# A change to a kernel

A Trainium2 kernel in Tile. Each change is traced through the code before it is run; then its result is given, and at the end why.

## The inputs

The reference program's inputs, by name, type and shape:

~~~text
x: float32 [12500, 16]
src: int32 [412500]
dst: int32 [412500]
edge_attr_8: float32 [412500, 8]
edge_weight: float32 [412500]
node_vec1: float32 [12500, 1]
L0_gnn_W_msg_tp: float32 [16, 8, 16]
L0_gnn_W_msg_lin: float32 [16, 16]
L0_gnn_W_upd_tp: float32 [16, 16, 16]
L0_gnn_W_upd_lin: float32 [16, 16]
L1_gnn_weight_matrix: float32 [8, 16, 16]
L1_gnn_bias: float32 [16]
L2_gnn_node_enc_w0: float32 [16, 64]
L2_gnn_node_enc_b0: float32 [64]
L2_gnn_node_enc_w1: float32 [64, 64]
L2_gnn_node_enc_b1: float32 [64]
L2_gnn_node_enc_g: float32 [64]
L2_gnn_node_enc_beta: float32 [64]
L2_gnn_edge_enc_w0: float32 [8, 64]
L2_gnn_edge_enc_b0: float32 [64]
L2_gnn_edge_enc_w1: float32 [64, 64]
L2_gnn_edge_enc_b1: float32 [64]
L2_gnn_edge_enc_g: float32 [64]
L2_gnn_edge_enc_beta: float32 [64]
L2_gnn_edge_blk_w0: float32 [2, 192, 64]
L2_gnn_edge_blk_b0: float32 [2, 64]
L2_gnn_edge_blk_w1: float32 [2, 64, 64]
L2_gnn_edge_blk_b1: float32 [2, 64]
L2_gnn_edge_blk_g: float32 [2, 64]
L2_gnn_edge_blk_beta: float32 [2, 64]
L2_gnn_node_blk_w0: float32 [2, 128, 64]
L2_gnn_node_blk_b0: float32 [2, 64]
L2_gnn_node_blk_w1: float32 [2, 64, 64]
L2_gnn_node_blk_b1: float32 [2, 64]
L2_gnn_node_blk_g: float32 [2, 64]
L2_gnn_node_blk_beta: float32 [2, 64]
L2_gnn_dec_w0: float32 [64, 64]
L2_gnn_dec_b0: float32 [64]
L2_gnn_dec_w1: float32 [64, 16]
L2_gnn_dec_b1: float32 [16]
L3_gnn_W1: float32 [32, 16]
L3_gnn_b1: float32 [32]
L3_gnn_W2: float32 [16, 32]
L3_gnn_b2: float32 [16]
~~~

## The kernel

This version passes the check below. Parts that the changes do not touch are left out, as marked.

~~~python
import math
from contextlib import ExitStack, contextmanager
import concourse.bass as bass
import concourse.tile as tile
from concourse import bass_isa, mybir
from concourse.bass import ds
from concourse.bass_types import dram_disjoint_views
from concourse.masks import make_identity
from concourse._compat import with_exitstack
F32 = mybir.dt.float32
BF16 = mybir.dt.bfloat16
I32 = mybir.dt.int32
# ... lines 13 to 16 left out
P = 128
# ... lines 18 to 32 left out
PG = 7
SG = 49
PARTS = [(0, 16), (16, 16), (32, TO)]
LAG = 5
# ... lines 37 to 40 left out
def tile_gnn(ctx: ExitStack, tc: tile.TileContext, a: dict, out: bass.AP):
    nc = tc.nc
    v, sc, pe, gp, sp = nc.vector, nc.scalar, nc.tensor, nc.gpsimd, nc.sync
# ... lines 44 to 50 left out
    consts = ctx.enter_context(tc.tile_pool(name="consts", bufs=1))
# ... lines 52 to 54 left out
    def banks(**bufs):
        with tc.tile_pool(name="psum", bufs=1, space=bass.MemoryType.PSUM) as pool:
# ... lines 57 to 60 left out
    def bank(tag):
        pool, bufs = now[0]
        return pool.tile([P, 512], F32, name=tag, bufs=bufs[tag])
    ident = consts.tile([P, P], F32, name="ident")
    make_identity(nc, ident)
    iota_row = consts.tile([P, P], F32, name="iota_row")
    gp.iota(iota_row, pattern=[[1, P]], base=0, channel_multiplier=0,
            allow_small_or_imprecise_dtypes=True)
    spare_row = consts.tile([P, 1], F32, name="spare_row")
    gp.iota(spare_row, pattern=[[0, 1]], base=NP, channel_multiplier=1,
            allow_small_or_imprecise_dtypes=True)
    earlier = consts.tile([P, P], F32, name="earlier")
# ... lines 73 to 75 left out
    iota_bf = consts.tile([P, P], BF16, name="iota_bf")
    v.tensor_copy(iota_bf, iota_row)
    iota_col = consts.tile([P, 1], F32, name="iota_col")
    gp.iota(iota_col, pattern=[[0, 1]], base=0, channel_multiplier=1, allow_small_or_imprecise_dtypes=True)
    minus_col = consts.tile([P, 1], F32, name="minus_col")
    v.tensor_scalar(minus_col, iota_col, -1.0, None, op0=ALU.mult)
    one_col = consts.tile([P, 1], F32, name="one_col")
    v.memset(one_col, 1.0)
    ones_r = consts.tile([P, P], BF16, name="ones_r")
    v.memset(ones_r, 0.0)
    v.memset(ones_r[0:3, :], 1.0)
    sel16 = consts.tile([P, 16], F32, name="sel16")
# ... lines 88 to 90 left out
    ones3 = consts.tile([3, P], BF16, name="ones3")
# ... lines 92 to 94 left out
    def load_w(name, src, rows, cols):
        t = consts.tile([rows, cols], F32, name=name)
        sp.dma_start(t, src)
        return t
    def load_b(name, src, n):
        t = consts.tile([P, n], F32, name=name)
        sp.dma_start(t, row_bc(src, n))
        return t
    def center(t, n):
        m = consts.tile([t.shape[0], 1], F32, name="row_mean", bufs=2)
# ... lines 105 to 107 left out
    def pair_diag(name, src, centered):
        d = consts.tile([P, P], F32, name=name)
        two = consts.tile([P, 64], F32, name=name + "_2")
# ... lines 111 to 118 left out
    def bias_rows(name, src, centered):
        b = consts.tile([3, 64], F32, name=name + "_f")
# ... lines 121 to 123 left out
        part = consts.tile([3, 3, 64], BF16, name=name + "_p")
        back = consts.tile([3, 64], F32, name=name + "_b")
        acc = consts.tile([3, 64], F32, name=name + "_a")
        for k in range(3):
            v.tensor_copy(part[:, k, :], b)
            v.tensor_copy(back, part[:, k, :])
            v.tensor_sub(b, b, back)
            if k == 0:
                v.tensor_scalar(acc, back, ident[0:3, 0:1], None, op0=ALU.mult)
            else:
                v.scalar_tensor_tensor(acc, back, ident[0:3, k:k + 1], acc, op0=ALU.mult, op1=ALU.add)
        r = consts.tile([P, 8, 64], BF16, name=name)
        v.memset(r, 0.0)
        v.tensor_copy(r[0:3], acc[:, None, :].to_broadcast([3, 8, 64]))
        return r.rearrange("p t f -> p (t f)")
    def rsqrt(y, s, n, pool, scale, eps):
        t = pool.tile([P, n], F32, name="rs_t")
        v.tensor_scalar(s, s, scale, eps, op0=ALU.mult, op1=ALU.add)
        v.tensor_single_scalar(t.bitcast(I32), s.bitcast(I32), 1, op=ALU.arith_shift_right)
        v.tensor_scalar(y.bitcast(I32), t.bitcast(I32), -1.0, float(RSQRT_SEED), op0=ALU.mult, op1=ALU.add)
        v.tensor_scalar(s, s, -0.5, None, op0=ALU.mult)
        for _ in range(3):
            v.tensor_mul(t, y, y)
            v.tensor_mul(t, t, s)
            v.scalar_tensor_tensor(y, t, 1.5, y, op0=ALU.add, op1=ALU.mult)
    def bc_last(t, n):
        return t[:, :, None].to_broadcast([t.shape[0], t.shape[1], n])
    def bc_mid(t, m):
        return t[:, None, :].to_broadcast([t.shape[0], m, t.shape[1]])
    wmsg = load_w("wmsg", a["L0_gnn_W_msg_tp"].rearrange("i j h -> i (j h)"), 16, 128)
    v.tensor_scalar(wmsg, wmsg, 1.0 / math.sqrt(16 * 8), None, op0=ALU.mult)
    wmsg_hj = consts.tile([16, 128], F32, name="wmsg_hj")
    v.tensor_copy(wmsg_hj.rearrange("i (h j) -> i h j", h=16), wmsg.rearrange("i (j h) -> i h j", j=8))
    wml = load_w("wml", a["L0_gnn_W_msg_lin"], 16, 16)
    v.tensor_scalar(wml, wml, 0.25, None, op0=ALU.mult)
    wupd = load_w("wupd", a["L0_gnn_W_upd_tp"].rearrange("i h k -> i (h k)"), 16, 256)
    v.tensor_scalar(wupd, wupd, 1.0 / 16.0, None, op0=ALU.mult)
    wul = load_w("wul", a["L0_gnn_W_upd_lin"], 16, 16)
    v.tensor_scalar(wul, wul, 0.25, None, op0=ALU.mult)
    w1t = load_w("w1t", a["L1_w_iao"], 16, 128)
    w1c = consts.tile([P, 16], F32, name="w1c")
    for j in range(8):
        sp.dma_start(w1c[16 * j:16 * j + 16, :], a["L1_w_iao"][:, 16 * j:16 * j + 16])
    b1_l1 = load_b("b1_l1", a["L1_gnn_bias"], 16)
    p2 = "L2_gnn_"
    ne_w0 = load_w("ne_w0", a[p2 + "node_enc_w0"], 16, 64)
    ne_b0 = load_b("ne_b0", a[p2 + "node_enc_b0"], 64)
    ne_w1 = load_w("ne_w1", a[p2 + "node_enc_w1"], 64, 64)
    center(ne_w1, 64)
    ne_b1 = load_b("ne_b1", a[p2 + "node_enc_b1"], 64)
    center(ne_b1, 64)
    ne_g = load_b("ne_g", a[p2 + "node_enc_g"], 64)
    ne_be = load_b("ne_be", a[p2 + "node_enc_beta"], 64)
    ee_w0 = consts.tile([P, 8, 64], F32, name="ee_w0")
    v.memset(ee_w0, 0.0)
    for t in range(TS):
        sp.dma_start(ee_w0[8 * t:8 * t + 8, t % 8, :], a[p2 + "edge_enc_w0"])
    ee_w0 = ee_w0.rearrange("p t f -> p (t f)")
    ec_w0 = consts.tile([P, 8, 64], F32, name="ec_w0")
    v.memset(ec_w0, 0.0)
    for t in range(8):
        sp.dma_start(ec_w0[WORDS * t:WORDS * t + 8, t, :], a[p2 + "edge_enc_w0"])
        sp.dma_start(ec_w0[WORDS * t + W_ONE:WORDS * t + W_ONE + 1, t, :], row_bc(a[p2 + "edge_enc_b0"], 64, 1))
    ec_w0 = ec_w0.rearrange("p t f -> p (t f)")
    ee_b0 = bias_rows("ee_b0", a[p2 + "edge_enc_b0"], False)
    ee_w1 = pair_diag("ee_w1", a[p2 + "edge_enc_w1"], True)
    ee_b1 = bias_rows("ee_b1", a[p2 + "edge_enc_b1"], True)
    ee_g = load_b("ee_g", a[p2 + "edge_enc_g"], 64)
    ee_be = load_b("ee_be", a[p2 + "edge_enc_beta"], 64)
    def twice(name, src):
        t = consts.tile([P, 1], F32, name=name)
        for k in range(2):
            sp.dma_start(t[64 * k:64 * k + 64, :], bass.AP(tensor=src.tensor, offset=src.offset, ap=[[1, 64], [1, 1]]))
        return t
    ee_g2 = twice("ee_g2", a[p2 + "edge_enc_g"])
    ee_be2 = twice("ee_be2", a[p2 + "edge_enc_beta"])
    eb, nb = [], []
    for s in range(2):
        w0, f = a[p2 + "edge_blk_w0"][s], {}
        f["w0e"] = pair_diag(f"eb_w0e{s}", w0[0:64, :], False)
        f["w0sd"] = consts.tile([64, 128], F32, name=f"eb_w0sd{s}")
        sp.dma_start(f["w0sd"][:, 0:64], w0[64:128, :])
# ... lines 206 to 211 stand in the diff
        f["g2"] = twice(f"eb_g2{s}", a[p2 + "edge_blk_g"][s])
        eb.append(f)
        f = {}
        f["w0"] = load_w(f"nb_w0{s}", a[p2 + "node_blk_w0"][s], 128, 64)
        f["b0"] = load_b(f"nb_b0{s}", a[p2 + "node_blk_b0"][s], 64)
        f["w1"] = load_w(f"nb_w1{s}", a[p2 + "node_blk_w1"][s], 64, 64)
        center(f["w1"], 64)
        f["b1"] = load_b(f"nb_b1{s}", a[p2 + "node_blk_b1"][s], 64)
        center(f["b1"], 64)
        f["g"] = load_b(f"nb_g{s}", a[p2 + "node_blk_g"][s], 64)
        f["be"] = load_b(f"nb_be{s}", a[p2 + "node_blk_beta"][s], 64)
        nb.append(f)
    eb[0]["sum_be"], eb[1]["sum_be"] = consts.tile([P, 64], F32, name="sum_be"), eb[1]["be"]
    v.tensor_add(eb[0]["sum_be"], eb[0]["be"], ee_be)
    be0 = twice("eb_be2", a[p2 + "edge_blk_beta"][0])
    be_w0e = consts.tile([P, 64], F32, name="be_w0e")
    with banks(**usual):
        pb0 = bank("pa")
        pe.matmul(pb0[:, 0:64], lhsT=be0[0:64, :].to_broadcast([64, P]), rhs=eb[1]["w0e"][0:64, 0:64], start=True,
                  stop=True)
        v.tensor_copy(be_w0e, pb0[:, 0:64])
    dec_w0 = load_w("dec_w0", a[p2 + "dec_w0"], 64, 64)
    dec_b0 = load_b("dec_b0", a[p2 + "dec_b0"], 64)
    dec_w1 = load_w("dec_w1", a[p2 + "dec_w1"], 64, 16)
    dec_b1 = load_b("dec_b1", a[p2 + "dec_b1"], 16)
    gw1 = load_w("gw1", a["L3_w1_t"], 16, 32)
    gb1 = load_b("gb1", a["L3_gnn_b1"], 32)
    gw2 = load_w("gw2", a["L3_w2_t"], 32, 16)
    gb2 = load_b("gb2", a["L3_gnn_b2"], 16)
    t_msg = dram.tile([NP, 128], F32, name="t_msg")
    t_l1 = dram.tile([NP, 128], F32, name="t_l1")
    t_src = [dram.tile([NP, 64], F32, name=f"t_src{s}") for s in range(2)]
    t_dst = [dram.tile([NP, 64], F32, name=f"t_dst{s}") for s in range(2)]
    t_gc = [dram.tile([NP, 16], F32, name=f"t_gc{s}") for s in range(2)]
    g_l0 = [dram.tile([NP + P, 16], F32, name=f"g_l0{r}") for r in range(REP)]
    g_l1 = dram.tile([NP + P, 17], F32, name="g_l1")
    g_l2 = [dram.tile([NP + P, 64], F32, name=f"g_l2{s}") for s in range(2)]
    g_gc = [dram.tile([NP + P, 16], F32, name=f"g_gc{s}") for s in range(2)]
    e_keep = dram.tile([NB, P, TS * 64], F32, name="e_keep")
    cells = nc.dram_tensor("cells", [ND * RM + SG * TL * P, WORDS], F32).ap()
    t_h = dram.tile([NP, 16], F32, name="t_h")
    g_e = dram.tile([NP, 64], F32, name="g_e")
    e_feat = [dram.tile([ND // 2, P, TT * P], F32, name=f"e_feat{s}") for s in range(2)]
    t_node = dram.tile([NP, 64], F32, name="t_node")
    slot_lo = nc.dram_tensor("slot_lo", [ND, 2 * TT * P], U8).ap()
    t_acc = dram.tile([NP, 16], F32, name="t_acc")
    m_over = dram.tile([ND, P, TO * 16], F32, name="m_over")
    def rows(t):
        return t[0:NP, :].rearrange("(p c) d -> p c d", c=C)
    X = keep.tile([P, C, 16], F32, name="X")
    H = keep.tile([P, C, 16], F32, name="H")
    DIS = keep.tile([P, C], F32, name="DIS")
    sp.dma_start(X, a["x"].rearrange("(p c) d -> p c d", c=C))
    with tc.tile_pool(name="prep", bufs=1) as wk:
        zero = wk.tile([P, (C + 1) * 64], F32, name="zero")
        v.memset(zero, 0.0)
        for t in [*g_l0, g_l1, *g_l2, *g_gc, t_acc]:
            sp.dma_start(t.rearrange("(p c) d -> p (c d)", p=P), zero[:, :t.shape[0] // P * t.shape[1]])
    cells_i = keep.tile([1, 1], I32, name="cells_i")
    est_i = keep.tile([1, P], I32, name="est_i")
    tall = keep.tile([P, 2], F32, name="tall")
    deg = keep.tile([P, ND], F32, name="deg")
    cur = keep.tile([P, 1], F32, name="cur")
    def window_starts(wk):
        n = NB * TS
        di = wk.tile([P, n], I32, name="ws_di")
        sp.dma_start(di, a["dst"].rearrange("(p j) -> p j", p=P))
        v.tensor_single_scalar(di, di, 7, op=ALU.arith_shift_right)
        df = wk.tile([P, n], F32, name="ws_df")
        v.tensor_copy(df, di)
        est = wk.tile([P, P], F32, name="ws_est")
        part = wk.tile([P, P], F32, name="ws_part")
        hit = wk.tile([P, n], F32, name="ws_hit")
        at = wk.tile([P, 4], F32, name="ws_at")
        num = wk.tile([P, 4], F32, name="ws_num")
        v.memset(est, 0.0)
        for j in range(4):
            v.tensor_scalar(at[:, j:j + 1], df[:, 0:1], float(j), None, op0=ALU.add)
            v.tensor_scalar(hit, df, at[:, j:j + 1], None, op0=ALU.is_equal)
            v.tensor_reduce(num[:, j:j + 1], hit, AX.X, ALU.add)
# ... lines 292 to 300 left out
    def sort_edges():
        with tc.tile_pool(name="ws", bufs=1) as wk:
            window_starts(wk)
        with tc.tile_pool(name="so1", bufs=1) as one, tc.tile_pool(name="so", bufs=2) as ed, \
# ... lines 305 to 317 left out
            k["before"] = one.tile([P, TL, TL], F32, name="before")
# ... lines 319 to 328 left out
            acc = [bank("acc") for _ in range(4)]
            for b in acc:
                pe.matmul(b, lhsT=nought[:, 0:P], rhs=nought, start=True, stop=True, skip_group_check=True)
# ... lines 332 to 336 left out
            k["ps"] = bank("po")
            k["pc"] = bank("pc")
            v.tensor_copy(k["pc"][:, 0:P], iota_row)
            et = mybir.EngineType
            with tc.For_i(0, ND, SG) as i, tc.manual_schedule(engines={et.PE, et.DVE, et.Activation, et.SP}):
                ws = [Window(i, g, k, ed) for g in range(SG)]
                ws[0].load()
                for g in range(SG + LAG):
# ... lines 345 to 356 left out
                    old, new = at(LAG), at(0)
# ... lines 358 to 364 left out
                    for w in new:
# ... lines 366 to 372 left out
                    for w in new:
# ... lines 374 to 379 left out
                    for w in new:
# ... lines 381 to 408 left out
    class Window:
# ... lines 410 to 443 left out
        def count(self):
            ps = self.k["ps"]
            for o, w in (0, self.k["tri"]), (2 * P, self.k["ones_bf"]):
                for t in range(0, TL, 2):
                    n = min(2, TL - t)
                    pe.matmul(ps[:, o:o + n * P], lhsT=w, rhs=self.ohs[:, t:t + n, :].rearrange("p t s -> p (t s)"),
                              start=o + t == 0, stop=o > 0 and t == TL - 1, skip_group_check=True)
# ... lines 451 to 471 left out
            v.tensor_tensor(eq, eq, self.k["before"], ALU.mult)
# ... lines 473 to 518 left out
        def slot_rows(self):
            pt = bank("pl")
# ... lines 521 to 536 left out
        def gather(self, *chunks):
            for i in chunks:
                t0, k = CHUNKS[i]
                self.got[i] = pl = bank("pl")
                for t in range(k):
                    o = (t0 + t) % 16 * P
                    pe.matmul(pl[:, t * P:(t + 1) * P], lhsT=self.hots[t0 // 16][:, o:o + P], rhs=self.win, start=True,
                              stop=True, skip_group_check=True)
# ... lines 545 to 556 left out
        def message(self, i):
# ... lines 558 to 560 left out
            if t0 < TC:
                for q in range(4):
                    r = slice(CAP * q, CAP * (q + 1))
# ... lines 564 to 568 left out
        def to_sources(self, acc):
            for t in range(TC):
                o = t % 8 * 64
                pe.matmul(acc[t // 8][0:C, o:o + 64], lhsT=self.hot[:, t, :],
                          rhs=self.k["parted"][self.g % 2][:, t, :, :].rearrange("p q f -> p (q f)"),
                          start=False, stop=True, skip_group_check=True)
    def node_linear(src, win, w, wout, wk, take):
        k0 = min(4, 512 // wout)
        for c in range(0, C, k0):
            k = min(k0, C - c)
            pt = bank("pt")
# ... lines 580 to 583 left out
            po = bank("po")
# ... lines 585 to 588 left out
    def biased(dst, b, then=None):
        def take(c, k, ps):
            v.tensor_tensor(dst[:, c:c + k, :], ps, bc_mid(b, k), ALU.add)
            if then is not None:
                sc.activation(dst[:, c:c + k, :], dst[:, c:c + k, :], then)
# ... lines 594 to 617 left out
    class Adding:
        def __init__(self, tables, idx, vals, n, w, ed, first=0):
            self.tables, self.idx, self.vals, self.n, self.w, self.ed, self.first = tables, idx, vals, n, w, ed, first
        def compare(self):
# ... lines 622 to 624 left out
            same = self.same = ed.tile([P, n, P], F32, name="same")
            for t0 in range(0, n, 4):
                k = min(4, n - t0)
                pt = bank("pt")
# ... lines 629 to 643 left out
        def sums(self):
# ... lines 645 to 647 left out
            for t0 in range(0, n, m):
                k = min(m, n - t0)
                po = bank("po")
# ... lines 651 to 670 left out
    def run_blocks(body):
        with tc.tile_pool(name="ed", bufs=2) as ed:
            with tc.For_i(0, NB, 1) as i:
                body(Block(i, ed))
    class Block:
        def __init__(self, at, ed):
            self.at, self.ed = at, ed
        def tile(self, name, shape, dtype=F32, bufs=None):
            return self.ed.tile([P, *shape], dtype, name=name, bufs=bufs)
# ... lines 680 to 699 left out
        def pairs_to_features(self, name, x):
            xt = self.tile(name, [8, P], bufs=1)
            for hf in range(2):
                pt = bank("pt")
# ... lines 704 to 709 left out
        def linear(self, xt, w, bias):
            banks = []
            for hf in range(2):
                po = bank("po")
                pe.matmul(po, lhsT=ones3, rhs=bias[0:3, :], start=True, stop=False, skip_group_check=True)
                for j in range(4):
                    pe.matmul(po[:, j * P:(j + 1) * P], lhsT=xt[:, 4 * hf + j, :], rhs=w,
                              start=False, stop=j == 3, skip_group_check=True)
                banks.append(po)
            return banks
        def norm(self, banks, g):
# ... lines 721 to 727 left out
            for hf in range(2):
                o = slice(8 * hf, 8 * hf + 8)
# ... lines 730 to 752 left out
    def l2_block(s):
        def body(b):
# ... lines 755 to 758 left out
            if s == 0:
                ea = b.load("ea", ea_v, [TS * 8])
                pt = bank("pt")
# ... lines 762 to 765 left out
                for hf in range(2):
                    k = slice(64 * hf, 64 * hf + 64)
                    po = bank("po")
                    pe.matmul(po, lhsT=ones3, rhs=ee_b0[0:3, :], start=True, stop=False, skip_group_check=True)
                    pe.matmul(po, lhsT=eat[k, :], rhs=ee_w0[k, :], start=False, stop=True, skip_group_check=True)
# ... lines 771 to 778 left out
            for hf in range(2):
                o = slice(8 * hf, 8 * hf + 8)
                po = bank("po")
                for j in range(4):
                    pe.matmul(po[:, j * P:(j + 1) * P], lhsT=et[:, 4 * hf + j, :], rhs=f["w0e"], start=j == 0,
                              stop=j == 3, skip_group_check=True)
# ... lines 785 to 787 left out
            y = b.norm(b.linear(b.pairs_to_features("ht", hid), f["w1"], f["b1"]), f["g"])
            v.tensor_tensor(y, y, bc_mid(f["be"], TS), ALU.add)
# ... lines 790 to 809 left out
    def l1_table():
        with tc.tile_pool(name="n1t", bufs=1) as wk:
# ... lines 812 to 831 left out
    class Summed:
# ... lines 833 to 855 left out
        def gather(self, i):
            if i == 0:
                self.x = bank("po")
            t0, k = GROUPS[i]
            for t in range(k if t0 < TC else 0):
                for q in range(4):
                    o = t * P + CAP * q
                    pe.matmul(self.x[CAP * q:CAP * (q + 1), (t0 + t) * 16:(t0 + t + 1) * 16], lhsT=self.hs[i][:, o:o + CAP],
                              rhs=self.tab[:, TC * q + t0 + t, :], start=True, stop=True, skip_group_check=True)
# ... lines 865 to 871 left out
    def over_windows(make):
        et = mybir.EngineType
        n = len(GROUPS)
        with tc.tile_pool(name="cw", bufs=2) as ed:
# ... lines 876 to 897 left out
    def l1_cells():
        class Messages(Summed):
# ... lines 900 to 907 left out
            def add(self, i):
                if i == 0:
                    self.acc = bank("po")
# ... lines 911 to 914 left out
            def end(self, k):
# ... lines 916 to 922 left out
                elif k == 2:
                    self.pt = bank("pt")
                    pe.transpose(self.pt[:, 0:P], self.got[:, 0:P], ident)
                elif k == 3:
                    self.turned = ed.tile([P, P], F32, name="gt1")
                    sc.copy(self.turned, self.pt[:, 0:P])
                elif k == 4:
                    pm = bank("pt")
# ... lines 931 to 933 left out
        with tc.tile_pool(name="l1t", bufs=1) as one:
# ... lines 935 to 938 left out
    class Pair:
        first_features = False
        new_features = False
        def __init__(self, m, ed):
            self.m, self.ed, self.ft, self.hot, self.ys = m, ed, {}, {}, {}
# ... lines 944 to 959 left out
        def blocks(self, c):
            return 4 if c < 9 else TO - 4
        def silu(self, po, c):
            n = self.blocks(c) * P
            self.hid = self.ed.tile([P, 4 * P], F32, name="hidn", bufs=3)
            sc.activation(self.hid[:, :n], po[:, :n], AF.Silu)
        def outs(self, c, w1, b1):
            k, po, hid = self.blocks(c), bank("po"), self.hid
            n = k * P
            pe.matmul(po[:, :n], lhsT=ones_r, rhs=b1[:, :n], start=True, stop=False, skip_group_check=True)
            for j in range(k):
                pe.matmul(po[:, j * P:(j + 1) * P], lhsT=hid[:, j * P:(j + 1) * P], rhs=w1, start=False,
                          stop=j == k - 1, skip_group_check=True)
            sq = self.ed.tile([P, 8, 64], F32, name="sq")
            sc.activation(flat(sq)[:, :n], po[:, :n], AF.Square)
            self.ys[c] = self.ed.tile([P, 4, P], F32, name="y", bufs=12)
            sc.copy(flat(self.ys[c])[:, :n], po[:, :n])
            return lambda: v.tensor_reduce(self.sums[:, 8 * c:8 * c + 2 * k], sq[:, :2 * k, :], AX.X, ALU.add)
        def normed(self):
            self.r = self.ed.tile([P, 2 * TT], F32, name="nr")
            rsqrt(self.r, self.sums, 2 * TT, self.ed, 1.0 / 64, EPS)
        def scale(self, c):
            k = self.blocks(c)
            w = flat(self.ys[c])[:, :k * P].rearrange("p (t f) -> p t f", f=64)
            v.tensor_tensor(w, w, bc_last(self.r[:, 8 * c:8 * c + 2 * k], 64), ALU.mult)
            hot = self.hot[c] = self.ed.tile([P, 2, 4, P], F32, name="hot2")
            for w in range(2):
                if c < 8:
                    lo = self.lod[:, w, 0:TC].rearrange("p (h t) -> p h t", h=2)[:, :, 2 * c:2 * c + 2]
                    v.tensor_tensor(hot[:, w].rearrange("p (h t) d -> p h t d", h=2),
                                    iota_row[:, None, None, :].to_broadcast([P, 2, 2, P]),
                                    lo[:, :, :, None].to_broadcast([P, 2, 2, P]), ALU.is_equal)
                else:
                    o = TC + 4 * (c - 8)
                    v.tensor_tensor(hot[:, w, :k, :], bc_mid(iota_row, k), bc_last(self.lod[:, w, o:o + k], P),
                                    ALU.is_equal)
        def turn(self, c):
            pt = bank("pt")
            for j in range(self.blocks(c)):
                pe.transpose(pt[:, j * P:(j + 1) * P], self.ys[c][:, j, :], ident)
            return pt
        def row(self, s, c):
            o = 4 * c * P
            return e_feat[s][ds(self.m, 1), :, o:o + self.blocks(c) * P].rearrange("o p f -> (o p) f")
        def to_targets(self, c):
            if c == 0:
                self.acc = bank("pa")
            y, hot = self.ys[c], self.hot[c]
            if c < 8:
                work = [(w, y[:, 2 * w + t, 64 * h:64 * h + 64], hot[:, w, 2 * h + t, :])
                        for t in range(2) for h in range(2) for w in range(2)]
            else:
                work = [(w, y[:, o, 64 * w:64 * w + 64], hot[:, w, o, :])
                        for o in range(self.blocks(c)) for w in range(2)]
            for i, (w, lhsT, rhs) in enumerate(work):
                pe.matmul(self.acc[64 * w:64 * w + 64, 0:P], lhsT=lhsT, rhs=rhs, start=c == 0 and i < 2,
                          stop=c == 9 and i >= len(work) - 2, skip_group_check=True)
        def total(self, g2):
            self.got = self.ed.tile([P, P], F32, name="got2")
            sc.activation(self.got, self.acc[:, 0:P], AF.Copy, scale=g2)
        def finish(self, be, before, after):
            ed = self.ed
            pt = bank("pt")
            pe.transpose(pt[:, 0:P], self.got, ident)
            add = ed.tile([P, 2, 64], F32, name="add2")
            sums = pt[:, 0:P].rearrange("p (d f) -> p d f", d=2)
            if before is None:
                v.tensor_copy(add, sums)
            else:
                v.tensor_tensor(add, sums, self.old, ALU.add)
            for w in range(2 if be is not None else 0):
                v.scalar_tensor_tensor(add[:, w, :], be, deg[:, ds(self.m * 2 + w, 1)], add[:, w, :], op0=ALU.mult,
                                       op1=ALU.add)
            sp.dma_start(after[ds(self.m * (2 * P), 2 * P), :].rearrange("(d p) f -> p d f", d=2), add)
        def load_sums(self, t):
            self.old = self.ed.tile([P, 2, 64], F32, name="old2", bufs=3)
            sp.dma_start(self.old, t[ds(self.m * (2 * P), 2 * P), :].rearrange("(d p) f -> p d f", d=2))
    def over_pairs(make):
        et = mybir.EngineType
        with tc.tile_pool(name="cp", bufs=2) as ed:
            with tc.For_i(0, ND // 2, PG) as i, tc.manual_schedule(engines={et.PE, et.DVE, et.Activation, et.SP}):
# ... lines 1041 to 1047 stand in the diff
                    new, old = (ws[g] if g < PG else None), (ws[g - 1] if g else None)
                    then = ws[g + 1] if g + 1 < PG else None
                    if new:
# ... lines 1051 to 1060 stand in the diff
                            then.load_more()
                        if new and c < 9:
                            new.hot_rows(c + 1)
                        if new and c < 10:
                            new.hidden(c)
                        if old:
                            if c == 0:
                                old.normed()
                            if c < 10:
                                old.scale(c)
                            if c:
                                old.features(c - 1)
                        if new and c:
                            reduce = new.output(c - 1)
                        if new and c < 10:
                            new.activate(c)
                        if old and c:
                            old.to_targets(c - 1)
                        if new and c:
                            reduce()
                        if ended and c == 1:
                            ended.end()
                            ended = None
                        if old:
                            old.also(c)
                        if old and c == 10:
                            old.total(old.gain)
                            ended = old
                ended.end()
    class Encoded(Pair):
        gain = ee_g2
        def load_more(self):
            self.over = self.ed.tile([P, 2, TO, 16], F32, name="over")
            sp.dma_start(self.over.rearrange("p d t f -> p d (t f)"),
                         m_over[ds(self.m * 2, 2), :, :].rearrange("d p f -> p d f"))
        def load_features(self, c):
            pass
        def start(self):
            Pair.start(self)
            self.idx = self.ed.tile([P, 2, TO], I32, name="idx")
            v.tensor_copy(self.idx, self.c[:, :, TC:, W_SRC].bitcast(I32))
            self.eat = {0: self.words(0)}
        def words(self, part):
            pt, n = bank("pt"), 8 * WORDS if part < 2 else TO * WORDS
            k = 2 if part < 2 else 1
            for h in range(k):
                t0 = 16 * h + 8 * part if part < 2 else TC
                for w in range(2):
                    o = (2 * h + w) * P
                    pe.transpose(pt[:n, o:o + P], flat(self.c[:, w, t0:t0 + n // WORDS, :]), ident)
            eat = self.ed.tile([P, 4, P], F32, name="eatt", bufs=3)
            sc.copy(eat[:n, :2 * k, :].rearrange("p k s -> p (k s)"), pt[:n, :2 * k * P])
            return eat
        def hot_rows(self, c):
            if c == 2:
                self.eat[1] = self.words(1)
            if c == 6:
                self.eat[2] = self.words(2)
        def hidden(self, c):
            self.po = po = bank("po")
            if c < 8:
                by = po.rearrange("p (w t s) -> p w t s", w=2, t=2)
                for t in range(2):
                    o = (2 * c + t) % 8 * 64
                    for h in range(2):
                        pe.matmul(by[64 * h:64 * h + 64, :, t, :], lhsT=ec_w0[:, o:o + 64],
                                  rhs=self.eat[c // 4][:, 2 * h:2 * h + 2, :], start=True, stop=True, skip_group_check=True)
            else:
                n = TO * WORDS
                for j in range(self.blocks(c)):
                    o = 4 * (c - 8) + j
                    for w in range(2):
                        pe.matmul(po[64 * w:64 * w + 64, j * P:(j + 1) * P], lhsT=ec_w0[:n, o * 64:(o + 1) * 64],
                                  rhs=self.eat[2][:n, w, :], start=True, stop=True, skip_group_check=True)
        def activate(self, c):
            self.silu(self.po, c)
        def output(self, c):
            return self.outs(c, ee_w1, ee_b1)
        def features(self, c):
            n = self.blocks(c) * P
            ft = self.ed.tile([P, 4 * P], F32, name="ft", bufs=3)
            sc.activation(ft[:, :n], self.turn(c)[:, :n], AF.Identity, bias=ee_be2, scale=ee_g2)
            sp.dma_start(self.row(0, c), ft[:, :n])
        def also(self, c):
            w, at = (0, c - 1) if c < 5 else (1, c - 5)
            idx, vals = self.idx[:, w, :], self.over[:, w]
            if at == 0:
                self.adding = Adding(g_l0, idx, vals, TO, 16, self.ed, TO * w)
                self.adding.compare()
            elif at == 1:
                self.adding.rows()
            elif at == 2:
                self.adding.sums()
                self.adding.add()
        def end(self):
            self.finish(None, None, g_e)
    def encode_cells():
        over_pairs(Encoded)
    def l2_cells(s):
        f = eb[s]
        class Updated(Pair):
            gain = f["g2"]
            tab = None
            def load_more(self):
                ed = self.ed
                self.us = self.places(0, 0, TC, "us2", 1)
                self.ud = self.places(1, 0, TC, "ud2", 1)
                self.uo = self.places(1, TC, TT, "uo2", 2)
                self.td = td = ed.tile([P, 2, 64], F32, name="td")
                sp.dma_start(td, t_dst[s][ds(self.m * (2 * P), 2 * P), :].rearrange("(d p) f -> p d f", d=2))
                self.load_sums(g_e if s == 0 else g_l2[0])
                self.xo = ed.tile([P, 2, TO, 64], F32, name="xo2", bufs=2)
                for w in range(2):
                    for t in range(TO):
                        gp.indirect_dma_start(out=self.xo[:, w, t, :], out_offset=None, in_=t_src[s],
                                              in_offset=bass.IndirectOffsetOnAxis(
                                                  ap=self.c[:, w, TC + t, W_SRC:W_SRC + 1].bitcast(I32), axis=0))
            def load_features(self, c):
                n = self.blocks(c) * P
                self.ft[c] = ft = self.ed.tile([P, 4 * P], F32, name="ft", bufs=15 if s == 0 else 6)
                sp.dma_start(ft[:, :n], self.row(s, c))
            def start(self):
                Pair.start(self)
                if s == 1:
                    v.tensor_tensor(self.td, self.td, bc_mid(be_w0e, 2), ALU.add)
                self.hd, self.hs = {}, {}
            def hot_rows(self, c):
                ed = self.ed
                hd = self.hd[c] = ed.tile([P, 2, 2, 2 * P], F32, name="hot_dt")
                if c < 8:
                    def of(u):
                        return u.rearrange("n w (h x) -> n w h x", h=2)[:, :, :, 2 * c * P:2 * (c + 1) * P]
                    hs = self.hs[c] = ed.tile([C, 2, 2, 2 * P], F32, name="hot_st")
                    v.tensor_scalar(hd, of(self.ud), iota_col, None, op0=ALU.is_equal)
                    v.tensor_scalar(hs, of(self.us), iota_col[:C, :], None, op0=ALU.is_equal)
                else:
                    o, n = (c - 8) * 4 * P, self.blocks(c) * P
                    v.tensor_scalar(hd.rearrange("p w h x -> p w (h x)")[:, :, :n], self.uo[:, :, o:o + n], iota_col, None,
# ... lines 1199 to 1210 stand in the diff
                    for w in range(2):
                        for h in range(2):
                            half(h, po[:, 2 * w * P:2 * (w + 1) * P], self.td[:, w, :], hd[:, w, h, :])
                    for t in range(2):
                        for q in range(4):
                            o = t * P + CAP * q
                            for h in range(2):
                                half(h, by[:, :, t, CAP * q:CAP * (q + 1)], self.tab[:, TC * q + 16 * h + 2 * c + t, :],
                                     hs[:, :, h, o:o + CAP], stop=True)
                else:
                    hd = hd.rearrange("p w h x -> p w (h x)")
                    for w in range(2):
                        half(w, po[:, :n], self.td[:, w, :], hd[:, w, :n])
                    for j in range(self.blocks(c)):
                        for w in range(2):
                            half(w, po[:, j * P:(j + 1) * P], self.xo[:, w, 4 * (c - 8) + j, :], ident, stop=True)
# ... lines 1227 to 1233 stand in the diff
                    ft = self.ft[c]
                    v.scalar_tensor_tensor(ft[:, :n], self.turn(c)[:, :n], f["g2"], ft[:, :n], op0=ALU.mult, op1=ALU.add)
                    sp.dma_start(self.row(1, c), ft[:, :n])
            def also(self, c):
                pass
            def end(self):
                self.finish(f["sum_be"], True, g_l2[s])
        def stage():
            with tc.tile_pool(name="l2t", bufs=1) as one:
                Updated.tab = table(one, t_src[s], 64)
                over_pairs(Updated)
        return stage
    def l3_cells(s):
        class Weighted(Summed):
            source = t_gc[s]
            by_dve = (0,)
            def values(self, i):
                t0, k = GROUPS[i]
                x = self.vals[i] = self.ed.tile([P, 9, 16], F32, name="xw", bufs=3)
                v.tensor_tensor(x[:, :k, :], self.rows(i), bc_last(self.c[:, t0:t0 + k, W_EW], 16), ALU.mult)
                v.memset(x[:, k:k + 1, :], 0.0)
            def add(self, i):
                if i == 0:
                    self.acc = bank("po")
                t0, k = GROUPS[i]
                x = self.vals[i].rearrange("p t f -> p (t f)")
                for t in range(k):
                    q = 32 * (t % 4)
                    pe.matmul(self.acc[q:q + 32, 0:P], lhsT=x[:, 16 * t:16 * t + 32], rhs=self.hd[i][:, t, :],
                              start=t0 + t < 4, stop=t0 + t >= TT - 4, skip_group_check=True)
            def end(self, k):
                if k == 1:
                    self.four = self.ed.tile([P, P], F32, name="four")
                    sc.copy(self.four, self.acc[:, 0:P])
                elif k == 2:
                    self.pb = bank("pt")
                    pe.matmul(self.pb[:, 0:16], lhsT=self.four, rhs=sel16, start=True, stop=True)
                elif k == 3:
                    sums = self.ed.tile([P, 16], F32, name="add3")
                    sc.copy(sums, self.pb[:, 0:16])
                    sp.dma_start(g_gc[s][ds(self.d * P, P), :], sums)
        def stage():
            with tc.tile_pool(name="l3t", bufs=1) as one:
                Weighted.tab = table(one, t_gc[s], 16)
                over_windows(Weighted)
        return stage
    with tc.tile_pool(name="n0", bufs=1) as wk:
        relu_ln(H, X, wk)
        with banks(**usual):
            table128(wmsg_hj, t_msg, wk)
    sort_edges()
    whole = ctx.enter_context(banks(**usual))
    def l0_table():
        with tc.tile_pool(name="n0t", bufs=1) as wk:
            table128(wmsg, t_msg, wk)
    on_cells(encode_cells, l0_block, l0_table)
    with tc.tile_pool(name="n1", bufs=1) as wk:
        acc = wk.tile([P, C, 16], F32, name="acc")
        sp.dma_start(acc, rows(g_l0[0]))
        for r in range(1, REP):
            more = wk.tile([P, C, 16], F32, name="more", bufs=2)
            sp.dma_start(more, rows(g_l0[r]))
            v.tensor_add(acc, acc, more)
        more = wk.tile([P, C, 16], F32, name="more", bufs=2)
        sp.dma_start(more, rows(t_acc))
        v.tensor_add(acc, acc, more)
        agg = wk.tile([P, C, 16], F32, name="agg")
        node_linear(acc, 16, wml, 16, wk, plain(agg))
        u = wk.tile([P, C, 16], F32, name="u")
        def bilinear(c, k, ps):
            prod = wk.tile([P, 2, 16, 16], F32, name="uprod", bufs=2)
            for j in range(k):
                v.tensor_tensor(prod[:, j], ps[:, j, :].rearrange("p (h o) -> p h o", h=16),
                                bc_last(agg[:, c + j, :], 16), ALU.mult)
            v.tensor_reduce(u[:, c:c + k, :], prod[:, :k].rearrange("p c h o -> p c o h"), AX.X, ALU.add)
        node_linear(H, 16, wupd, 256, wk, bilinear)
        sc.activation(u, u, AF.Silu)
        u2 = wk.tile([P, C, 16], F32, name="u2")
        node_linear(u, 16, wul, 16, wk, plain(u2))
        v.tensor_add(X, X, H)
# ... lines 1314 to 1326 left out
    with tc.tile_pool(name="n2", bufs=1) as wk:
# ... lines 1328 to 1335 left out
        some = wk.tile([P, C], F32, name="some")
        v.tensor_scalar(some, wdeg, 0.0, None, op0=ALU.is_gt)
# ... lines 1338 to 1349 left out
    def node_update(s, wk):
        f = nb[s]
        hid = wk.tile([P, C, 64], F32, name="hid")
        with tc.tile_pool(name="nu", bufs=1) as one:
# ... lines 1354 to 1358 left out
        node_linear(hid, 64, f["w1"], 64, wk, biased(y, f["b1"]))
# ... lines 1360 to 1364 left out
    with tc.tile_pool(name="n3", bufs=1) as wk:
# ... lines 1366 to 1369 left out
    with tc.tile_pool(name="n4", bufs=1) as wk:
# ... lines 1371 to 1386 left out
    with tc.tile_pool(name="n5", bufs=1) as wk:
# ... lines 1388 to 1395 left out
    with tc.tile_pool(name="n6", bufs=1) as wk:
# ... lines 1397 to 1447 left out
~~~

## The check

Each version is built for the chip and then run in the instruction-level simulator with its race detector on. The run must end, and the outputs must be finite and agree with the reference within bounds. A version can fail by a data race, a semaphore race, a deadlock, NaN or inf, wrong values, a read of memory that it has not written, or a refusal by the build. The simulator fills memory that was never written with NaN and refuses most reads of bytes that still belong to an earlier tile. Tile gives a tile its slot at its first write; tiles of one tag take their slots in the order in which the code first writes them, while other ready work may be reordered; a deadlock over slots is found when the kernel is built.

## Change 1, to the kernel above

~~~diff
--- before.py
+++ after.py
@@ -206,6 +206,10 @@
         sp.dma_start(f["w0sd"][:, 64:128], w0[128:192, :])
         f["b0"] = load_b(f"eb_b0{s}", a[p2 + "edge_blk_b0"][s], 64)
         f["w1"] = pair_diag(f"eb_w1{s}", a[p2 + "edge_blk_w1"][s], True)
+        f["w1x"] = consts.tile([P, P], F32, name=f"eb_w1x{s}")
+        v.memset(f["w1x"], 0.0)
+        sp.dma_start(f["w1x"][0:64, 64:128], f["w1"][64:128, 64:128])
+        sp.dma_start(f["w1x"][64:128, 0:64], f["w1"][0:64, 0:64])
         f["b1"] = bias_rows(f"eb_b1{s}", a[p2 + "edge_blk_b1"][s], True)
         f["g"] = load_b(f"eb_g{s}", a[p2 + "edge_blk_g"][s], 64)
         f["be"] = load_b(f"eb_be{s}", a[p2 + "edge_blk_beta"][s], 64)
@@ -1041,7 +1045,7 @@
                 ws = [make(i + g, ed) for g in range(PG)]
                 ws[0].load()
                 ws[0].load_more()
-                for c in range(3):
+                for c in range(4):
                     ws[0].load_features(c)
                 ended = None
                 for g in range(PG + 1):
@@ -1051,10 +1055,10 @@
                         new.start()
                         new.hot_rows(0)
                     for c in range(11):
-                        if new and c < 7:
-                            new.load_features(c + 3)
-                        elif then and c >= 8:
-                            then.load_features(c - 8)
+                        if new and c < 6:
+                            new.load_features(c + 4)
+                        elif then and 6 < c:
+                            then.load_features(c - 7)
                         if then and c == 5:
                             then.load()
                         if then and c == 7:
@@ -1199,12 +1203,19 @@
                                     op0=ALU.is_equal)
             def hidden(self, c):
                 n = self.blocks(c) * P
-                self.po = po = bank("po")
+                if c % 2 == 0:
+                    self.pos = [bank("po") for _ in range(2)]
+                    for half in range(2):
+                        for e in range(2):
+                            h, m = (half + e) % 2, self.blocks(c + e) * P
+                            x = slice(64 * h, 64 * h + 64)
+                            pe.matmul(self.pos[e][64 * half:64 * half + 64, :m], lhsT=f["w0e"][x, x],
+                                      rhs=self.ft[c + e][x, :m], start=True, stop=False, skip_group_check=True)
+                self.po = po = self.pos[c % 2]
                 hd = self.hd[c]
                 def half(h, out, lhsT, rhs, start=False, stop=False):
-                    pe.matmul(out[64 * h:64 * h + 64], lhsT=lhsT, rhs=rhs, start=start, stop=stop, skip_group_check=True)
-                for h in range(2):
-                    half(h, po[:, :n], f["w0e"][:, 64 * h:64 * h + 64], self.ft[c][:, :n], start=True)
+                    o = 64 * ((h + c) % 2)
+                    pe.matmul(out[o:o + 64], lhsT=lhsT, rhs=rhs, start=start, stop=stop, skip_group_check=True)
                 if c < 8:
                     hs = self.hs[c]
                     by = po.rearrange("p (w t s) -> p w t s", w=2, t=2)
@@ -1227,7 +1238,7 @@
             def activate(self, c):
                 self.silu(self.po, c)
             def output(self, c):
-                return self.outs(c, f["w1"], f["b1"])
+                return self.outs(c, f["w1x"] if c % 2 else f["w1"], f["b1"])
             def features(self, c):
                 if s == 0:
                     n = self.blocks(c) * P
~~~

### Trace

1. Hunks in order.
   - Hunk 1: adds `eb_w1x{s}`, a [128,128] F32 const, zeroed by VectorE, with two 64x64 blocks filled by DMA from `f["w1"]`.
   - Hunk 2: the prologue calls `load_features(c)` for four chunks, not three (tag "ft", SP queue).
   - Hunk 3: in `over_pairs`, chunk c+4 is loaded while c < 6, and the next pair's chunk c-7 while c > 6.
   - Hunk 4: `hidden` takes two "po" banks at even c and runs 64x64 products for chunks c and c+1, with odd chunks swapped between partition halves.
   - Hunk 5: `output` uses `w1x` for odd chunks.

2. Hunk 1: are the bytes of `w1x` written before they are read? `v.memset(f["w1x"], 0.0)` covers the whole tile, and the two copies fill [0:64,64:128] and [64:128,0:64] from the diagonal blocks of `f["w1"]`, which `pair_diag` produces one line earlier. The name is new, the operands are SBUF on both sides, and Tile orders memset, copy and matmul. The cost is 512 bytes per partition for each of two s. Nothing is unwritten.

3. Hunks 4 and 5: does the half swap cancel? For e=0, h equals `half`, so rows 64h of `ft[c]` go through `w0e[x,x]` to rows 64h. For e=1, h is `1 - half`, so feature half 1 lands on rows 0 to 63 and half 0 on rows 64 to 127.
   The inner `half` has `o = 64 * ((h + c) % 2)`. For c=3, h=0 gives o=64 and h=1 gives o=0, which agrees. In `outs`, `hid` is lhsT with its partitions as the contraction. Rows 0:64 of an odd chunk carry half 1, and `w1x[0:64,64:128]` sends them to columns 64:128 with the half-1 block. The values agree. For c=8, e=1 the width is `blocks(9) * P`, the width chunk 9 is later read at. No index breaks.

4. Does one start clear another's partial sum? Each of `pos[0]` and `pos[1]` receives one start per 64-partition half, before any accumulating product for its chunk. The Trainium skill's PSUM page makes the zero region the bank times the written quadrants, so rows 0:64 and 64:128 are separate. The two row tiles used within one bank write different quadrants, and that page's collision is per bank and quadrant. Products added later by `half` have start False. This closes.

5. Is `ft[c+1]` loaded when even `hidden(c)` reads it? At c=0 the prologue has loaded chunks 0 to 3 and iteration 0 loads 4. At c=4, chunks to 8 are loaded. Iteration 5 loads 9, and `hidden(8)` reads 8 and 9. For the next pair, iterations 7 to 10 load 0 to 3. Each chunk is loaded exactly once: four plus six makes ten.

6. "po" demand: at even c the code takes two banks in `hidden(c)` and one in `output(c-1)`, before `activate(c)` reads the first. Whether that fits depends on the count in `usual`, which is among the lines left out, so no conclusion is drawn.

7. Does the ring of "ft" tiles still hold the longer prefetch? The line is `bufs=15 if s == 0 else 6`. For s == 1, only `hidden` reads a chunk, since the printed store in `features` is under `if s == 0`. Load c+4 reuses the slot of chunk c-2, read by `hidden` no later than iteration c-2. For example, load 8 at c=4 reuses chunk 2's slot, read at c=2. Six slots suffice.

8. For s == 0 a chunk lives longer: `features(c)` updates `ft[c]` in place and then runs `sp.dma_start(self.row(1, c), ft[:, :n])`. That runs for the old pair, one pass of g later, as `old.features(c - 1)` in iteration c.
   Count the loads from the start. Pair 0 makes ten (slots 0 to 9). Pair 1's chunks 0 to 3 are loaded in pass g=0 at c=7 to 10 (slots 10 to 13). In pass g=1, c=0 loads chunk 4 (slot 14). All 15 slots are now held: no `features` call has run, because `if old` fails for g=0 and `if c` fails at c=0.

9. Pass g=1, c=1: `new.load_features(c + 4)` loads chunk 5, the sixteenth tile, which needs slot 0, pair 0's `ft[0]`. The last access to that tile is the store in `old.features(0)`, further down the same iteration c=1. Both the load and the store are `sp.dma_start`.

10. Can the store go first? The loop is under `tc.manual_schedule(engines={et.PE, et.DVE, et.Activation, et.SP})`, which names SP, so these queues keep the written order. The load stands ahead of the store on SP and waits for a slot that only that store frees. Engines other than SP may proceed, but none of them can free it.

11. Did the old distance avoid this? There, g=1 c=1 loaded chunk 4 as the fifteenth tile, a free slot. At c=2, chunk 5 needed pair 0's `ft[0]`, whose store was written in iteration 1. So 15 was exactly enough for distance three, and distance four needs one more. A later trip agrees: c=5 loads chunk 9 into the slot of the old pair's chunk 4, and `old.features(4)` is also in c=5, below the load.

12. Weighing: the arithmetic of the swap, the weights and the PSUM starts agree, and the s == 1 ring fits. The s == 0 ring is one slot short from g=1, c=1, and the cycle lies on one ordered queue. It does not depend on timing, and slot deadlocks are found when the kernel is built, so no race or value comparison would be reached first. The forecast is a deadlock over the "ft" slots.

Verdict before the run: it deadlocks (chance of passing: 4 in 100).

### Result

The version deadlocked.

~~~text
DeadlockException: Deadlock detected!
Tile ft_29725 (needed by I-29726, InstDMACopy from kernel.py::1185) is waiting for a slot of tag 'ft' (without tag= or offset=, a tile's tag is its name) of pool 'cp' (bufs=15); all of that tag's slots are held by ft_29224, ft_29226, ft_29228, ft_29230, ft_29239, ft_29273, ft_29312, ft_29357, ft_29396, ft_29441, ft_29525, ft_29603, ft_29636, ft_29655, ft_29672.
If the tiles on a line above must be live at the same time, raise bufs= for their tag or give some of them another tag.
  line 1455, in kernel: with tile.TileContext(nc) as tc:
~~~

## Trying a fix

Steps 8 to 10 found it: `ft_29725` is the sixteenth "ft" tile, chunk 5 of pair 1, and the fifteen holders are the loads before it. A repair must put the store of `old.features(c - 1)` ahead of that load on SP; reordering needs no sixteenth slot, hence no SBUF.

~~~diff
--- before.py
+++ after.py
@@ -1056,8 +1056,4 @@
                         new.hot_rows(0)
                     for c in range(11):
-                        if new and c < 6:
-                            new.load_features(c + 4)
-                        elif then and 6 < c:
-                            then.load_features(c - 7)
                         if then and c == 5:
                             then.load()
@@ -1075,4 +1071,8 @@
                             if c:
                                 old.features(c - 1)
+                        if new and c < 6:
+                            new.load_features(c + 4)
+                        elif then and 6 < c:
+                            then.load_features(c - 7)
                         if new and c:
                             reduce = new.output(c - 1)
~~~

With 15 slots, load c+4 reuses the old pair's chunk c-1, whose store now stands above it; next-pair load c-7 reuses old chunk c-2, stored one iteration earlier. `hidden` at even c still finds chunk c+1 loaded at c-3, and the s == 1 ring only gains slack. No tile is added. What remains is a second fault hidden by the build's stop: the "po" count in a left-out line, or the row tiles in one bank. Passing is likely. Chance of passing: 82 in 100.

The patched version passed the check.

The pass confirms that the store-before-load order cures the fault, within the check and not on a chip. For s == 0, a load at c >= 1 now stands behind the old pair's store of that iteration on SP, where there is an old pair. "A repair must put the store" first is too strict: a sixteenth "ft" slot, 2 KiB per partition, would also let that load go ahead, if SBUF has the room. "load c+4 reuses the old pair's chunk c-1" fails at c = 0, where the slot is unused or two pairs old, and in pass g = 0, which has no old pair. "loaded at c-3" holds from c = 4; earlier chunks come from the prologue or previous pass.

## Why change 1 failed

The deciding rule is the slot count against the order on one queue: a load that needs a held slot must stand after the access that frees it, when both stand on one queue that keeps its written order. It comes from the printed `bufs` and the order written in `over_pairs`. At distance three, the store that freed a slot was written at least one iteration before the load that needed it.

On a chip. The build stops while the instructions are being ordered, so no program exists and nothing reaches a chip.

The trace in hindsight. The forecast was right, by the real cause. Steps 8 and 9 decided it, and step 11's recount of the old distance also holds.

Step 10 took the kept order on SP from `manual_schedule`, whose rules are not printed; the deadlock agrees with it, and so does the pass once load and store change places. Step 6 left "po" demand open because `usual` is left out; the patched version changes no bank, so its pass settles that the banks suffice in the check. It also bears out the half swap of step 3 and `w1x` of step 2 for the simulator. Step 4 closed the row tiles on different quadrants, but the Trainium skill's PSUM page also quotes a vendor rule that different row tiles may not access one bank at the same time, so the pass does not settle the patched version's row tiles for a chip.

Step 7's six slots for s == 1 ran, but with the loads of the c loop written below `hidden(c)`.

To carry over. When a prefetch distance grows under a fixed schedule, count the live tiles of the tag at each load, including those the previous pair still holds. Then check whether the access that frees the needed slot, or anything that access waits for, is written after that load on the load's own ordered queue. If it is, move the load or add a slot.
